# A change to a kernel

A Trainium2 kernel in raw Bass. Each change is traced through the code before it is run; then its result is given, and at the end why.

## The inputs

From the reference program:

~~~python
kernel_name = 'mk_decoder_preln_d1_seqx_r8_e34ec3'
~~~

The reference program's inputs, by name, type and shape:

~~~text
x: float32 [16, 128, 256]
ctx_512: float32 [16, 128, 64]
L0_attn_W_qkv: float32 [256, 3072]
L0_attn_W_out: float32 [2048, 256]
L0_attn_s: float32 [1, 8, 4]
L0_xattn_Wq: float32 [2048, 256]
L0_xattn_w_kc_q: float32 [16, 128, 192]
L0_xattn_w_kc_kv: float32 [16, 128, 64]
L0_xattn_W_qr: float32 [16, 192, 64]
L0_xattn_W_kr: float32 [16, 64, 64]
L0_xattn_Wo: float32 [256, 2048]
L0_ffn_router_w: float32 [8, 256]
L0_ffn_norm_w: float32 [256]
L0_ffn_gate_w: float32 [8, 256, 128]
L0_ffn_up_w: float32 [8, 256, 128]
L0_ffn_down_w: float32 [8, 128, 256]
~~~

## The kernel

This version passes the check below. Parts that the changes do not touch are left out, as marked.

~~~python
import numpy as np
import concourse.bass as bass
from concourse import mybir
from contextlib import ExitStack
F32 = mybir.dt.float32
ALU = mybir.AluOpType
ACT = mybir.ActivationFunctionType
AX = mybir.AxisListType
F32R = mybir.dt.float32r
P = 128
NB = 16
D = 256
DC = D // P
# ... lines 14 to 18 left out
SPLIT_OUT, SPLIT_FFN, NSPLIT = 6, 10, 16
# ... lines 20 to 24 left out
class Batch:
    def __init__(self, turn, c):
        self.turn, self.c = turn, c
    def __add__(self, k):
        return Batch(self.turn, self.c + k)
    def at(self, per, k):
        fixed = self.c * per + k
        return fixed if self.turn is None else self.turn * (2 * per) + fixed
    @property
    def parity(self):
        return self.c % 2
    def after(self, first):
        return self.turn is not None or self.c >= first
def decoder_layer(nc, x, ctx, wqkv, wout, sink, wqr_t, wkr_t, wkcq_t, wq, wkckv, wo_t, router, norm_w,
                  experts, ident, mask, rope, rope_c, tri, out):
    with ExitStack() as stack:
# ... lines 41 to 46 left out
        X = sb("X", [P, NB * D])
# ... lines 48 to 53 left out
        wout_sb = [sb(f"wout_{x}", [P, 16, D], F32R) for x in ("hi", "lo")]
# ... lines 55 to 61 left out
        KB16 = 16 * D * 4
        wkcq_sb = over("wkcq_sb", [96, 2, 16, P], F32, "big_w_hi", 0)
        wq_sb = over("wq_sb", [P, 16, D], F32, "big_w_hi", KB16)
        wo_sb = over("wo_sb", [P, 16, D], F32, "big_w_hi", 2 * KB16)
        fold_a = over("fold_a", [P, DC, 8, P], F32, "wout_hi", 0)
        fold_n = [over("fold_n_hi", [P, 8, D], F32R, "wout_hi", KB16 // 2),
                  over("fold_n_lo", [P, 8, D], F32R, "wout_lo", 0)]
# ... lines 69 to 78 left out
        xn = [sb(f"xn{i}", [P, D]) for i in range(2)]
# ... lines 80 to 126 left out
        score_ps = [bank("score_ps0"), bank("score_ps1")]
# ... lines 128 to 134 left out
        w_hi, w_lo = sem("w_hi"), sem("w_lo")
# ... lines 136 to 138 left out
        class Sems:
            def __init__(self, name, units, masked):
# ... lines 141 to 146 left out
                self.xn_t_ready = s("xn_t_ready")
                self.x_added = s("x_added")
                if units:
                    self.scored = s("scored")
                    self.peaked = s("peaked")
                    self.shift_ready = s("shift_ready")
                    self.exped = s("exped")
                    self.summed = s("summed")
                    self.inv_ready = s("inv_ready")
                    self.normed = s("normed")
                    self.p_turned = s("p_turned")
                    self.p_t0_ready = s("p_t0_ready")
                    self.p_t1_ready = s("p_t1_ready")
                    self.pv_done = s("pv_done")
                    self.o_hi = s("o_hi")
                    self.o_ready = s("o_ready")
                    self.o_used = s("o_used")
# ... lines 164 to 169 stand in the diff
        roped_done = sem("self_roped_done")
        qk_turned = sem("self_qk_turned")
        k_hi = sem("self_k_hi")
        q_hi = sem("self_q_hi")
        k_ready = sem("self_k_ready")
        q_ready = sem("self_q_ready")
        g_done, g_out = sem("fold_g_done"), sem("fold_g_out")
        b_done, b_out = sem("fold_b_done"), sem("fold_b_out")
        at_done, at_out = sem("fold_at_done"), sem("fold_at_out")
        a_done, a_out = sem("fold_a_done"), sem("fold_a_out")
        n_done, n_hi, n_out = sem("fold_n_done"), sem("fold_n_hi"), sem("fold_n_out")
        kv_copied = sem("cross_kv_copied")
# ... lines 182 to 219 left out
        def x_of(b):
            if b.turn is None:
                return X[:, b.c * D:(b.c + 1) * D]
            return X[:, bass.ds(b.turn * (2 * D) + b.c * D, D)]
        def loop(eng, body, first, last):
            with eng.Fori(first // 2, last // 2) as turn:
                for c in range(2):
                    body(Batch(turn, c))
# ... lines 228 to 231 left out
        CROSS_TURNS = [("kv", 0), ("p0", 0), ("p1", 0), ("ln", 1), ("p0", 1), ("p1", 1)]
        def turn_bank(turns, kind, u):
            return turn_ps[turns.index((kind, u)) % 2]
        def wait_turn_bank(eng, s, turns, b, kind, u, exists):
# ... lines 236 to 251 left out
            elif k == "ln":
                eng.wait_ge(s.xn_t_ready, b.at(1, 2 if s is A else 3))
# ... lines 254 to 267 left out
        def cross_exists(c, kind, u):
# ... lines 269 to 288 left out
        def _(sp):
            def load_chunk(k, src):
# ... lines 291 to 293 left out
                elif n >= NSTAGE:
                    before = n - NSTAGE if n - NSTAGE < SPLIT_FFN else n - NSTAGE - 1
                    sp.wait_ge(w_lo, before + 1)
                sp.dma_start(stage[n % NSTAGE][:], src).then_inc(ld_stage[n % NSTAGE], 16)
            x_v = x.rearrange("b s d -> s b d")
            X_v = X[:].rearrange("p (b d) -> p b d", d=D)
# ... lines 300 to 312 left out
            sp.wait_ge(w_lo, SPLIT_FFN + 1 - NSTAGE)
# ... lines 314 to 322 left out
            for k in range(SPLIT_FFN, NSPLIT):
                load_chunk(k, experts[:, k - SPLIT_FFN])
            def store(b):
                sp.wait_ge(F.x_added, b.at(1, 1))
# ... lines 327 to 331 left out
            loop(sp, store, 0, NB)
            sp.wait_ge(stored, 16 * NB)
        @block.tensor
        def _(pe):
# ... lines 336 to 341 left out
            def layernorm_turn(s, b, ps):
                pe.wait_ge(s.xn_ready, b.at(1, 1))
                for c in range(DC):
                    last = turn(ps[:, c * P:(c + 1) * P], xn[b.parity][:, c * P:(c + 1) * P])
                last.then_inc(s.ln_turned, 1)
            def scores(s, b, u, queries, keys):
                for half in range(2):
                    if b.after(1) or u:
                        pe.wait_ge(s.peaked, b.at(2 * s.U, 2 * u - 1 + half))
                    for m in (2 * half, 2 * half + 1):
                        last = product(score_ps[half][:, (m % 2) * D:(m % 2 + 1) * D],
                                       [q[:, m, :] for q in queries], keys, True, True)
                    last.then_inc(s.scored, 1)
            def turn_weights(s, b, u, turns, exists):
                pe.wait_ge(s.normed, b.at(s.U, u - 2 + 1))
                for j in range(2):
                    wait_turn_bank(pe, s, turns, b, f"p{j}", u, exists)
                    ps = turn_bank(turns, f"p{j}", u)
                    for m in range(4):
                        last = turn(ps[:, m * P:(m + 1) * P], probs[unit_buf(s, b, u - 2)][:, 2 * m + j, :])
                    last.then_inc(s.p_turned, 1)
# ... lines 363 to 371 left out
            def project_out(s, b, u, weights):
                first, w = (u - 3) % s.U == 0, (u - 3) % s.U
                pe.wait_ge(s.o_ready, b.at(s.U, u - 2))
                if first:
                    done = (u - 3) // s.U
                    if b.c + done > 0 or b.turn is not None:
                        pe.wait_ge(s.x_added, b.at(1, done))
                for m in range(4):
                    last = product(y_ps[:, 0:D], [o[:, m, :] for o in head_out[(u - 3) % 2]],
                                   [x[:, 4 * w + m, :] for x in weights], first and m == 0,
                                   w == s.U - 1 and m == 3)
                last.then_inc(s.o_used, 1)
            def project(b, seq, wait_load=False):
                if seq == 0:
                    pe.wait_ge(A.xn_t_ready, b.at(1, 1))
                if wait_load:
                    pe.wait_ge(w_lo, seq + 1)
# ... lines 389 to 406 left out
            def self_step(b, u, more=True, more2=True, filler=None):
# ... lines 408 to 412 left out
                first = b.turn is None and b.c == 0 and u == 0
                for tb, what in turned:
                    turn_qk(tb, what, b, u)
                if u == 0 and more:
                    wait_turn_bank(pe, A, SELF_TURNS, b, "ln", 0, self_exists)
                    layernorm_turn(A, b + 1, turn_bank(SELF_TURNS, "ln", 0))
                if b.after(1) or u >= 3:
                    weigh_self(b, u)
                for mb, what in made[:1]:
                    project(mb, PROJ.index(what), first)
                if b.after(1) or u >= 2:
                    turn_weights(A, b, u, SELF_TURNS, self_exists)
                for mb, what in made[1:]:
                    project(mb, PROJ.index(what), first)
                if filler:
                    filler()
                if b.after(1) or u >= 3:
                    if b.turn is None and b.c == 0:
                        pe.wait_ge(w_lo, SPLIT_FFN)
                    project_out(A, b, u, wout_sb)
            def self_batch(b, more=True, more2=True):
                for u in range(4):
                    self_step(b, u, more, more2)
            b0, before = Batch(None, 0), Batch(None, -1)
            pe.wait_ge(ld_ident, 16)
            layernorm_turn(A, b0, turn_bank(SELF_TURNS, "ln", 0))
# ... lines 439 to 447 left out
            loop(pe, self_batch, 2, NB - 2)
# ... lines 449 to 451 left out
            end = Batch(None, NB)
            def head(i, j):
                return 8 * (i // 4) + 4 * j + i % 4
            def fold_first(v):
                pe.wait_ge(A.peaked, 8 * NB - 1 + v)
                for m in range(4):
                    for c in range(2):
                        for j in range(2):
                            h = head(4 * v + m, j)
                            last = nc.tensor.matmul(score_ps[v][j * HD:(j + 1) * HD, m * P:(m + 1) * P],
# ... lines 462 to 470 left out
            def fold_third(t):
# ... lines 472 to 474 left out
                for i in range(2):
                    for j in range(2):
                        cols = slice(((2 * t + i) % 4) * P + j * HD, ((2 * t + i) % 4) * P + (j + 1) * HD)
                        last = nc.tensor.matmul(score_ps[t % 2][j * HD:(j + 1) * HD, i * D:(i + 1) * D],
# ... lines 479 to 481 left out
            def fold_last(t):
# ... lines 483 to 485 left out
                for c in range(DC):
                    for i in range(2):
                        last = turn(proj_ps[t % 2][:, (2 * c + i) * P:(2 * c + i + 1) * P],
                                    fold_at[t % 2][:, i * D + c * P:i * D + (c + 1) * P])
                last.then_inc(a_done, 1)
            def fold_out(t):
                if t >= 2:
                    pe.wait_ge(n_out, t - 1)
                for i in range(2):
                    for j in range(2):
                        h = head(2 * t + i, j)
                        last = nc.tensor.matmul(turn_ps[t % 2][j * HD:(j + 1) * HD, i * D:(i + 1) * D],
                                                wkckv_sb[:, h, :], wo_sb[:, h, :], start=True, stop=True)
                last.then_inc(n_done, 1)
            def turn_latents(b, step_b):
                pe.wait_ge(kv_copied, b.at(1, 1))
                wait_turn_bank(pe, C, CROSS_TURNS, step_b, "kv", 0, cross_exists)
                turn(turn_bank(CROSS_TURNS, "kv", 0)[:, 0:P],
# ... lines 504 to 509 left out
            for u, filler in enumerate(((fold_first, 1), (fold_second, 0))):
                weigh_self(end, u)
                turn_weights(A, end, u, SELF_TURNS, self_exists)
                filler[0](filler[1])
                project_out(A, end, u, wout_sb)
            weigh_self(end, 2)
# ... lines 516 to 518 left out
            project_out(A, end, 2, wout_sb)
            pe.wait_ge(A.p_t0_ready, 4 * NB)
            pe.wait_ge(A.p_t1_ready, 4 * NB)
            for t in range(1, 4):
                fold_third(t)
                fold_out(t - 1)
                fold_last(t - 1)
            fold_out(3)
            fold_last(3)
            pe.wait_ge(n_out, 4)
            layernorm_turn(C, b0, turn_bank(CROSS_TURNS, "ln", 1))
            turn_latents(b0, before)
            def latent_queries(b, u):
                if u == 0:
                    pe.wait_ge(C.xn_t_ready, b.at(1, 1))
                if b.after(1):
                    pe.wait_ge(cq_ready, b.at(2, u - 1))
                for m in range(4):
                    for c in range(DC):
                        last = nc.tensor.matmul(proj_ps[u][:, m * P:(m + 1) * P],
                                                fold_a[:, c, 4 * u + m, :], xn_tf[b.parity][:, c, :],
                                                start=(c == 0), stop=(c == DC - 1))
                last.then_inc(cq_done, 1)
            def weigh_cross(b, u):
# ... lines 543 to 549 stand in the diff
                scores(C, b, u, q_t[u], [k[:, 0].rearrange("p j k -> p (j k)") for k in k_bd[b.parity]])
                if u == 0 and more:
                    turn_latents(b + 1, b)
                if u == 1 and more2:
                    wait_turn_bank(pe, C, CROSS_TURNS, b, "ln", 1, cross_exists)
                    layernorm_turn(C, b + 2, turn_bank(CROSS_TURNS, "ln", 1))
                ahead = b.after(2) or (b.after(1) and u >= 1)
                if ahead:
                    weigh_cross(b, u)
                if more:
# ... lines 560 to 565 stand in the diff
                for u in range(2):
                    cross_step(b, u, more, more2)
            pe.wait_ge(a_out, 3)
            latent_queries(b0, 0)
            pe.wait_ge(a_out, 4)
            latent_queries(b0, 1)
            wait_turn_bank(pe, C, CROSS_TURNS, before, "ln", 1, cross_exists)
            layernorm_turn(C, b0 + 1, turn_bank(CROSS_TURNS, "ln", 1))
            cross_batch(b0)
# ... lines 575 to 585 stand in the diff
                layernorm_turn(F, b, pv_ps[:, P:3 * P])
            def experts_in(b, half):
                cols = slice(half * 512, (half + 1) * 512)
                if b.after(1):
                    pe.wait_ge(silu_ready, b.at(2, half - 1))
                for c in range(DC):
                    last = product(score_ps[half][:], [t[:, c, :] for t in xn_t[b.parity]],
                                   [w[:, c, cols] for w in gate_sb], c == 0, c == DC - 1)
                last.then_inc(gate_done, 1)
                if b.after(1):
                    pe.wait_ge(hidden_ready, b.at(2, half - 1))
                for c in range(DC):
                    last = product(proj_ps[half][:], [t[:, c, :] for t in xn_t[b.parity]],
                                   [w[:, c, cols] for w in up_sb], c == 0, c == DC - 1)
                last.then_inc(up_done, 1)
# ... lines 601 to 607 left out
            def experts_out(b, half):
                pe.wait_ge(h_t_ready, b.at(2, half + 1))
                if half == 0 and b.after(1):
                    pe.wait_ge(F.x_added, b.at(1, 0))
                for e in range(4):
                    last = product(y_ps[:, 0:D], [t[:, e, :] for t in hidden_t[half]],
                                   [w[:, 4 * half + e, :] for w in down_sb], half == 0 and e == 0,
                                   half == 1 and e == 3)
                last.then_inc(down_done, 1)
            def ffn_batch(b, more=True, first=False):
                pe.wait_ge(F.xn_t_ready, b.at(1, 1))
                for c in range(DC):
                    last = product(pv_ps[:, 0:8], [t[:, c, :] for t in xn_t[b.parity]],
                                   [w[:, c, :] for w in router_w], c == 0, c == DC - 1)
                last.then_inc(logit_done, 1)
                if not first:
                    experts_in(b, 0)
                if b.after(1):
                    turn_hidden(b + -1, 1)
# ... lines 627 to 642 stand in the diff
            ffn_batch(b0, first=True)
            ffn_batch(b0 + 1)
            loop(pe, ffn_batch, 2, NB - 2)
            ffn_batch(Batch(None, NB - 2))
            ffn_batch(Batch(None, NB - 1), False)
            turn_hidden(Batch(None, NB - 1), 1)
            experts_out(Batch(None, NB - 1), 0)
            experts_out(Batch(None, NB - 1), 1)
        @block.vector
        def _(dve):
            steps = [0]
            def then(ins):
# ... lines 655 to 670 left out
            def deviations(s, group, first, last):
                dve.wait_ge(s.stats, last)
                for b in range(first, last):
                    ins = nc.vector.bn_aggr(ln_mv[:, b, :], ln_st[:, b * 6:(b + 1) * 6])
                then(ins)
                cols = slice(first, last)
# ... lines 677 to 680 left out
            def layernorm(s, b):
                p = b.parity
                if b.turn is None:
                    mean, rs = ln_mv[:, b.c, 0:1], ln_rs[:, b.c:b.c + 1]
                else:
                    mean = ln_mv[:].rearrange("p b k -> p (b k)")[:, bass.ds(b.turn * 4 + b.c * 2, 1)]
                    rs = ln_rs[:, bass.ds(b.turn * 2 + b.c, 1)]
                if b.after(2):
                    dve.wait_ge(s.ln_turned, b.at(1, -1))
                nc.vector.tensor_scalar(xn[p][:], x_of(b), mean, rs, ALU.subtract, ALU.mult)\
                    .then_inc(s.xn_ready, 1)
            def peaks(s, b, u, between):
# ... lines 693 to 695 left out
                for half in range(2):
                    dve.wait_ge(s.scored, b.at(2 * s.U, 2 * u + half + 1))
                    nc.vector.memset(gate_keeper[:, 2 * buf + half:2 * buf + half + 1], 0.0)
                    for i in range(4):
                        h = 4 * half + i
                        start = sink_sb[:, 8 * u + h:8 * u + h + 1] if s.masked else MASKED
                        last = nc.vector.tensor_tensor_reduce(
                            out=probs[buf][:, h, :], in0=score_ps[half][:, i * P:(i + 1) * P],
                            in1=mask_sb[:], scale=1.0, scalar=start,
                            op0=ALU.add, op1=ALU.max, accum_out=peak[:, buf, h:h + 1])
                    last.then_inc(s.peaked, 1)
                    cols = slice(4 * half, 4 * half + 4)
                    dve.wait_ge(s.peaked, b.at(2 * s.U, 2 * u + half + 1))
                    last = nc.vector.tensor_scalar(neg_peak[:, buf, cols], peak[:, buf, cols], -1.0, None,
                                                   ALU.mult)
                    if s.masked:
                        last = nc.vector.tensor_tensor(
# ... lines 713 to 733 left out
            def split(k):
                dve.wait_ge(w_hi, k + 1)
                hi, lo = split_place(k)
                low_half(lo, stage[staged(k) % NSTAGE][:], hi).then_inc(w_lo, 1)
            def take_tokens(s, b, ps):
                dve.wait_ge(s.xn_t_hi, b.at(1, 1))
                hi, lo = xn_t[b.parity]
                low_half(flat(lo), ps, flat(hi)).then_inc(s.xn_t_ready, 1)
# ... lines 742 to 745 left out
            def add_residual(s, b):
                dve.wait_ge(s.o_used, b.at(s.U, s.U))
                nc.vector.tensor_tensor(x_of(b), y_ps[:, 0:D], x_of(b), ALU.add).then_inc(s.x_added, 1)
# ... lines 749 to 775 left out
            def self_step(b, u, more=True, more2=True):
                _, rotated, turned = self_inputs(b, u, more)
                def low_halves():
                    for tb, what in turned:
                        take_qk(tb, what, u)
                    if u == 0 and more:
                        take_tokens(A, b + 1, turn_bank(SELF_TURNS, "ln", 0)[:, 0:D])
# ... lines 783 to 793 left out
                if u == 1 and more2:
                    layernorm(A, b + 2)
# ... lines 796 to 803 left out
            def self_batch(b, more=True, more2=True):
                for u in range(4):
                    self_step(b, u, more, more2)
# ... lines 807 to 811 left out
            layernorm(A, b0)
            layernorm(A, b0 + 1)
            split(0)
            take_tokens(A, b0, turn_bank(SELF_TURNS, "ln", 0)[:, 0:D])
# ... lines 816 to 832 left out
            loop(dve, self_batch, 2, NB - 2)
            self_batch(Batch(None, NB - 2), True, False)
            self_batch(Batch(None, NB - 1), False, False)
            end = Batch(None, NB)
# ... lines 837 to 839 left out
            def fold_out(t):
                dve.wait_ge(n_hi, t + 1)
                hi, lo = [flat(n)[:, t * 512:(t + 1) * 512] for n in fold_n]
                low_half(lo, turn_ps[t % 2][:], hi).then_inc(n_out, 1)
            def fold_a_out(t):
                dve.wait_ge(a_done, t + 1)
                nc.vector.tensor_copy(fold_a[:, :, 2 * t:2 * t + 2, :],
                                      proj_ps[t % 2][:].rearrange("p (c i k) -> p c i k", c=DC, i=2))\
                    .then_inc(a_out, 1)
            take_heads(A, end, 0)
            take_weights(A, end, 0, SELF_TURNS)
            statistics_after(A, C, end + -2)
            take_heads(A, end, 1)
            take_weights(A, end, 1, SELF_TURNS)
            fold_b_out(0)
            take_heads(A, end, 2)
# ... lines 856 to 869 stand in the diff
                dve.wait_ge(cq_hi, b.at(2, u + 1))
                hi, lo = q_t[u]
                low_half(flat(lo), proj_ps[u][:], flat(hi)).then_inc(cq_ready, 1)
            def take_latents(b):
                dve.wait_ge(kv_t_hi, b.at(1, 1))
                hi, lo = k_bd[b.parity]
                ps = turn_bank(CROSS_TURNS, "kv", 0)
                low_half(lo[0:HD, 0, 0, :], ps[0:HD, 0:P], hi[0:HD, 0, 0, :])
                low_half(lo[HD:P, 0, 1, :], ps[HD:P, 0:P], hi[HD:P, 0, 1, :]).then_inc(kv_t_ready, 1)
            def cross_step(b, u, more=True, more2=True):
                def low_halves():
                    if u == 0:
                        if more:
                            take_latents(b + 1)
                        take_queries(b, 1)
                    elif more:
                        take_queries(b + 1, 0)
                    if b.after(2) or (b.after(1) and u >= 1):
                        take_heads(C, b, u)
                if u == 1 and b.after(2):
                    add_residual(C, b + -2)
                peaks(C, b, u, low_halves)
                if b.after(1):
                    take_weights(C, b, u, CROSS_TURNS)
                if u == 0 and more2:
                    layernorm(C, b + 2)
                inverse_sums(C, b, u)
                if u == 1 and b.after(2):
                    statistics_after(C, F, b + -2)
            def cross_batch(b, more=True, more2=True):
                for u in range(2):
                    cross_step(b, u, more, more2)
# ... lines 902 to 912 stand in the diff
                then(nc.vector.tensor_tensor(ln_var[:, cols], ln_mv[:, cols, 1], ln_rs[:, cols], ALU.mult))
                then(nc.vector.tensor_tensor(ln_var[:, cols], ln_var[:, cols], ln_rs[:, cols], ALU.mult))
                nc.vector.tensor_scalar(ln_var[:, cols], ln_var[:, cols], RMS_EPS, None, ALU.add)\
# ... lines 916 to 921 stand in the diff
                                        ALU.mult).then_inc(rw_ready, 1)
            dve.wait_ge(rw_ready, 2)
            nc.vector.tensor_copy(router_w[0][:], router_f[:]).then_inc(rw_ready, 1)
# ... lines 925 to 937 stand in the diff
            statistics_after(C, F, end + -1)
            def router(b):
                p = b.parity
                k = [0]
                rs = (rms_rs[:, b.c:b.c + 1] if b.turn is None else
                      rms_rs[:, bass.ds(b.turn * 2 + b.c, 1)])
                def then(ins):
                    k[0] += 1
                    ins.then_inc(r_step, 1)
                    dve.wait_ge(r_step, b.at(RSTEPS, k[0]))
                dve.wait_ge(logit_done, b.at(1, 1))
                nc.vector.tensor_scalar(r_log[:], pv_ps[:, 0:8], rs, None, ALU.mult).then_inc(logit_read, 1)
# ... lines 950 to 968 left out
            def expert_act(b, half):
# ... lines 970 to 972 left out
                nc.vector.scalar_tensor_tensor(out=gate_s[half], in0=gate_t[half], scalar=1.0,
                                               in1=score_ps[half][:], op0=ALU.add, op1=ALU.mult)\
# ... lines 975 to 980 left out
                for e in range(4):
                    cols = slice(e * P, (e + 1) * P)
                    last = nc.vector.scalar_tensor_tensor(
# ... lines 984 to 991 left out
            def ffn_residual(b):
                dve.wait_ge(down_done, b.at(2, 2))
                nc.vector.tensor_tensor(x_of(b), y_ps[:, 0:D], x_of(b), ALU.add).then_inc(F.x_added, 1)
            def ffn_batch(b, more=True, more2=True):
                router(b)
                expert_act(b, 0)
                if b.after(1):
                    take_hidden(b + -1, 1)
                if more:
                    take_tokens(F, b + 1, pv_ps[:, P:3 * P])
                if more2:
                    layernorm(F, b + 2)
                expert_act(b, 1)
                take_hidden(b, 0)
# ... lines 1006 to 1012 stand in the diff
            ffn_batch(Batch(None, NB - 1), False, False)
            take_hidden(Batch(None, NB - 1), 1)
            ffn_residual(Batch(None, NB - 1))
        @block.scalar
        def _(act):
            def split(k):
                wait_staged(act, staged(k))
                nc.scalar.activation(split_place(k)[0], stage[staged(k) % NSTAGE][:], ACT.Copy).then_inc(w_hi, 1)
            def take_tokens(s, b, ps):
                act.wait_ge(s.ln_turned, b.at(1, 1))
                if s is C:
                    nc.scalar.activation(flat(xn_tf[b.parity]), ps, ACT.Copy).then_inc(s.xn_t_ready, 1)
                else:
                    nc.scalar.activation(flat(xn_t[b.parity][0]), ps, ACT.Copy).then_inc(s.xn_t_hi, 1)
# ... lines 1027 to 1050 left out
            def roots(group, cols):
                act.wait_ge(var_ready, group + 1)
                nc.scalar.activation(ln_std[:, cols], ln_var[:, cols], ACT.Sqrt).then_inc(std_ready, 1)
            def fetch_exp_table(k):
                nc.scalar.activation(table_keeper[:, k:k + 1], ident_sb[:, 0:1], ACT.Exp)
# ... lines 1056 to 1086 left out
            def self_step(b, u, more=True, more2=True):
# ... lines 1088 to 1095 left out
                if u == 0 and more:
                    if b.after(1):
                        act.wait_ge(projected, b.at(NPROJ, 0))
                    take_tokens(A, b + 1, turn_bank(SELF_TURNS, "ln", 0)[:, 0:D])
# ... lines 1100 to 1107 left out
                if b.turn is None and (b.c, u) == (1, 1):
                    roots(2, slice(4, NB))
            def self_batch(b, more=True, more2=True):
                for u in range(4):
                    self_step(b, u, more, more2)
            b0 = Batch(None, 0)
            roots(0, slice(0, 2))
            split(0)
            take_tokens(A, b0, turn_bank(SELF_TURNS, "ln", 0)[:, 0:D])
# ... lines 1117 to 1122 left out
            roots(1, slice(2, 4))
            fetch_exp_table(0)
# ... lines 1125 to 1132 left out
            loop(act, self_batch, 2, NB - 2)
            self_batch(Batch(None, NB - 2), True, False)
            self_batch(Batch(None, NB - 1), False, False)
            end = Batch(None, NB)
            def fold_g_out(v):
                act.wait_ge(g_done, v + 1)
                nc.scalar.activation(fold_g[v], score_ps[v][:], ACT.Copy).then_inc(g_out, 1)
            def fold_at_out(t):
                act.wait_ge(at_done, t + 1)
                if t >= 2:
                    act.wait_ge(a_done, t - 1)
                nc.scalar.activation(fold_at[t % 2], score_ps[t % 2][:], ACT.Copy).then_inc(at_out, 1)
            def fold_out(t):
                act.wait_ge(n_done, t + 1)
                nc.scalar.activation(flat(fold_n[0])[:, t * 512:(t + 1) * 512], turn_ps[t % 2][:], ACT.Copy)\
                    .then_inc(n_hi, 1)
            for u in range(2):
                fold_g_out(u)
                take_heads(A, end, u)
                take_weights(A, end, u, SELF_TURNS)
# ... lines 1153 to 1163 stand in the diff
            def take_latents(b):
                act.wait_ge(kv_turned, b.at(1, 1))
                if b.after(2):
                    act.wait_ge(C.scored, b.at(4, -4))
                ps = turn_bank(CROSS_TURNS, "kv", 0)
                nc.scalar.activation(k_bd[b.parity][0][0:HD, 0, 0, :], ps[0:HD, 0:P], ACT.Copy)
                nc.scalar.activation(k_bd[b.parity][0][HD:P, 0, 1, :], ps[HD:P, 0:P], ACT.Copy)\
                    .then_inc(kv_t_hi, 1)
            def take_queries(b, u):
                act.wait_ge(cq_done, b.at(2, u + 1))
                if b.after(1):
                    act.wait_ge(C.scored, b.at(4, 2 * (u - 2) + 2))
                nc.scalar.activation(flat(q_t[u][0]), proj_ps[u][:], ACT.Copy)\
                    .then_inc(cq_hi, 1)
            def cross_step(b, u, more=True, more2=True):
                def between():
                    if b.after(1):
                        take_weights(C, b, u, CROSS_TURNS)
                if u == 0 and more:
                    take_latents(b + 1)
                if u == 1 and more2:
                    act.wait_ge(cq_done, b.at(2, 2))
                    take_tokens(C, b + 2, turn_bank(CROSS_TURNS, "ln", 1)[:, 0:D])
                if b.after(2) or (b.after(1) and u >= 1):
                    take_heads(C, b, u)
                exponentials(C, b, u, between)
                if more:
                    take_queries(b + 1, u)
                k = split_in(b, u, 0)
                if k:
                    split(k)
            def cross_batch(b, more=True, more2=True):
                for u in range(2):
                    cross_step(b, u, more, more2)
            take_tokens(C, b0, turn_bank(CROSS_TURNS, "ln", 1)[:, 0:D])
            take_latents(b0)
            take_queries(b0, 0)
            take_queries(b0, 1)
            take_tokens(C, b0 + 1, turn_bank(CROSS_TURNS, "ln", 1)[:, 0:D])
# ... lines 1203 to 1217 stand in the diff
                    act.wait_ge(up_done, b.at(2, -2))
                take_tokens(F, b, pv_ps[:, P:3 * P])
            def gate_tanhs(b, half):
                act.wait_ge(gate_done, b.at(2, half + 1))
                if b.after(1):
                    act.wait_ge(silu_ready, b.at(2, half - 1))
                nc.scalar.activation(gate_t[half], score_ps[half][:], ACT.Tanh, scale=0.5)\
                    .then_inc(gate_tanh, 1)
            def take_hidden(b, half):
                act.wait_ge(h_turned, b.at(2, half + 1))
                if b.after(1):
                    act.wait_ge(down_done, b.at(2, half - 1))
                nc.scalar.activation(flat(hidden_t[half][0]), turn_ps[half][:], ACT.Copy).then_inc(h_t_hi, 1)
            def ffn_batch(b, more=True):
                act.wait_ge(r_arg_ready, b.at(1, 1))
                if b.after(1):
                    act.wait_ge(r_ready, b.at(1, 0))
                nc.scalar.activation(r_exp[:], r_arg[:], ACT.Exp).then_inc(r_exped, 1)
                gate_tanhs(b, 0)
                if b.after(1):
                    take_hidden(b + -1, 1)
                if more:
                    ffn_tokens(b + 1)
# ... lines 1241 to 1248 stand in the diff
            ffn_batch(Batch(None, NB - 1), False)
            take_hidden(Batch(None, NB - 1), 1)
        @block.gpsimd
        def _(pool):
            def normalise(s, b, u):
                buf = unit_buf(s, b, u)
                pool.wait_ge(s.inv_ready, b.at(s.U, u + 1))
                nc.gpsimd.tensor_tensor(probs[buf][:], probs[buf][:],
                                        inv_sum[:, buf, :][:, :, None].to_broadcast([P, 8, P]), ALU.mult)\
                    .then_inc(s.normed, 1)
            def add_rotated(b, what):
                r = ROPED.index(what)
# ... lines 1261 to 1263 left out
                for t in range(2):
                    last = nc.gpsimd.tensor_tensor(dst[:, :, t, :], rot_a[buf][:, :, t, :],
                                                   rot_b[buf][:, :, 1 - t, :], ALU.add)
                last.then_inc(roped_done, 1)
            def split(k):
                pool.wait_ge(w_hi, k + 1)
                pool.wait_ge(w_lo, k)
                hi, lo = split_place(k)
                nc.gpsimd.tensor_tensor(lo, stage[staged(k) % NSTAGE][:], hi.bitcast(F32), ALU.subtract)\
                    .then_inc(w_lo, 1)
# ... lines 1274 to 1290 left out
            pool.dma_start(X[:].rearrange("p (b d) -> p b d", d=D)[:, 4:NB],
# ... lines 1292 to 1296 left out
            loop(pool, self_batch, 2, NB - 2)
            self_batch(Batch(None, NB - 2))
            self_batch(Batch(None, NB - 1), False)
            end = Batch(None, NB)
            normalise(A, end, -1)
# ... lines 1302 to 1328 left out
            def cross_step(b, u, more2=True):
                if b.after(1) or u:
                    normalise(C, b, u - 1)
                if u == 0:
                    copy_values(b)
                elif more2:
                    copy_keys(b + 2)
                k = split_in(b, u, 1)
                if k:
                    split(k)
            def cross_batch(b, more2=True):
                for u in range(2):
                    cross_step(b, u, more2)
# ... lines 1342 to 1344 left out
            cross_batch(b0)
            cross_batch(b0 + 1)
            loop(pool, cross_batch, 2, NB - 2)
            cross_batch(Batch(None, NB - 2), False)
            cross_batch(Batch(None, NB - 1), False)
            normalise(C, end, -1)
# ... lines 1351 to 1362 left out
def _layouts(x, ctx_512, L0_attn_W_qkv, L0_attn_W_out, L0_attn_s, L0_xattn_Wq, L0_xattn_w_kc_q,
# ... lines 1364 to 1367 left out
    wq = L0_attn_W_qkv[:, :2048].reshape(D, 4, 2, 4, HD).transpose(0, 1, 3, 2, 4).reshape(D, 4, 512)
# ... lines 1369 to 1371 left out
    wout = L0_attn_W_out.reshape(4, 2, 4, HD, D).transpose(0, 2, 1, 3, 4).reshape(2048, D)
# ... lines 1373 to 1384 left out
    inward = lambda w: rows(w.transpose(1, 0, 2).reshape(D, 1024))
# ... lines 1386 to 1395 left out
def kernel(**inputs):
# ... lines 1397 to 1404 left out
    args["out"] = nc.dram_tensor("out_y", (NB, P, D), F32, kind="ExternalOutput").ap()
    decoder_layer(nc, **args)
    return run_bass_kernel_spmd(nc, [arrays], core_ids=[0]).results[0]["out_y"]
~~~

## The check

Each version is built for the chip and then run in the instruction-level simulator with its race detector on. The run must end, and the outputs must be finite and agree with the reference within bounds. A version can fail by a data race, a semaphore race, a deadlock, NaN or inf, wrong values, a read of memory that it has not written, or a refusal by the build. The simulator fills memory that was never written with NaN and refuses most reads of bytes that still belong to an earlier tile.

## Change 1, to the kernel above

~~~diff
--- before.py
+++ after.py
@@ -164,6 +164,7 @@
         A = Sems("self", 4, True)
         C = Sems("cross", 2, False)
         F = Sems("ffn", 0, False)
+        EARLY = NB - 4
         projected = sem("self_projected")
         proj_out = sem("self_proj_out")
         rot_done = sem("self_rot_done")
@@ -543,7 +544,7 @@
                 vb = b + (-1 if u else -2)
                 pe.wait_ge(v_copied, vb.at(1, 1))
                 weigh_values(C, b, u, lambda j: v_n[vb.parity][:, 0, :])
-            def cross_step(b, u, more=True, more2=True):
+            def cross_step(b, u, more=True, more2=True, filler=None):
                 pe.wait_ge(cq_ready, b.at(2, u + 1))
                 if u == 0:
                     pe.wait_ge(kv_t_ready, b.at(1, 1))
@@ -560,6 +561,8 @@
                     latent_queries(b + 1, u)
                 if b.after(1):
                     turn_weights(C, b, u, CROSS_TURNS, cross_exists)
+                if filler:
+                    filler()
                 if ahead:
                     project_out(C, b, u, fold_n)
             def cross_batch(b, more=True, more2=True):
@@ -575,11 +578,7 @@
             cross_batch(b0 + 1)
             loop(pe, cross_batch, 2, NB - 2)
             cross_batch(Batch(None, NB - 2), True, False)
-            cross_batch(Batch(None, NB - 1), False, False)
-            for u in range(2):
-                weigh_cross(end, u)
-                turn_weights(C, end, u, CROSS_TURNS, cross_exists)
-                project_out(C, end, u, fold_n)
+            cross_step(Batch(None, NB - 1), 0, False, False)
             def ffn_turn(b):
                 if b.after(1):
                     pe.wait_ge(logit_read, b.at(1, 0))
@@ -627,16 +626,27 @@
                     experts_out(b + -1, 0)
                 if more:
                     ffn_turn(b + 1)
-                experts_in(b, 1)
+                if not first:
+                    experts_in(b, 1)
                 turn_hidden(b, 0)
                 if b.after(1):
                     experts_out(b + -1, 1)
-            pe.wait_ge(C.peaked, 4 * NB)
-            layernorm_turn(F, b0, score_ps[1][:, 0:D])
-            pe.wait_ge(w_lo, NSPLIT)
-            pe.wait_ge(F.xn_t_ready, 1)
+            def first_tokens():
+                pe.wait_ge(C.peaked, 4 * NB)
+                layernorm_turn(F, b0, score_ps[1][:, 0:D])
+            def first_products():
+                pe.wait_ge(w_lo, NSPLIT)
+                pe.wait_ge(F.xn_t_ready, 1)
+                experts_in(b0, 0)
+            cross_step(Batch(None, NB - 1), 1, False, False, first_tokens)
+            for u in range(2):
+                weigh_cross(end, u)
+                turn_weights(C, end, u, CROSS_TURNS, cross_exists)
+                if u == 1:
+                    first_products()
+                project_out(C, end, u, fold_n)
             weigh_cross(end + 1, 0)
-            experts_in(b0, 0)
+            experts_in(b0, 1)
             project_out(C, end + 1, 0, fold_n)
             pe.wait_ge(rw_ready, 4)
             pe.wait_ge(C.x_added, NB)
@@ -856,14 +866,11 @@
             fold_b_out(1)
             add_residual(A, end + -1)
             statistics_after(A, C, end + -1)
-            for t in range(2):
-                fold_out(t)
-                fold_a_out(t)
             deviations(C, 3, 0, NB)
             nc.vector.memset(mask_sb[:], 0.0).then_inc(zeroed, 1)
             layernorm(C, b0)
             layernorm(C, b0 + 1)
-            for t in range(2, 4):
+            for t in range(0, 4):
                 fold_out(t)
                 fold_a_out(t)
             def take_queries(b, u):
@@ -902,11 +909,6 @@
             dve.wait_ge(zeroed, 2)
             take_latents(b0)
             take_queries(b0, 0)
-            cross_batch(b0)
-            cross_batch(b0 + 1)
-            loop(dve, cross_batch, 2, NB - 2)
-            cross_batch(Batch(None, NB - 2), True, False)
-            cross_batch(Batch(None, NB - 1), False, False)
             def ffn_deviations(group, first, last):
                 cols = slice(first, last)
                 deviations(F, group, first, last)
@@ -916,6 +918,15 @@
                     .then_inc(var_ready, 1)
                 dve.wait_ge(var_ready, group + 2)
                 inverse_root(group + 1, cols, rms_rs)
+            cross_batch(b0)
+            cross_batch(b0 + 1)
+            loop(dve, cross_batch, 2, NB - 2)
+            cross_step(Batch(None, NB - 2), 0, True, False)
+            ffn_deviations(4, 0, EARLY)
+            layernorm(F, b0)
+            layernorm(F, b0 + 1)
+            cross_step(Batch(None, NB - 2), 1, True, False)
+            cross_batch(Batch(None, NB - 1), False, False)
             dve.wait_ge(ld_ffn, 16 * 3)
             for c in range(DC):
                 nc.vector.tensor_scalar(router_f[:, c, :], router_sb[:, c, :], norm_sb[:, c:c + 1], None,
@@ -925,13 +936,11 @@
             dve.wait_ge(rw_ready, 3)
             low_half(router_w[1][:], router_f[:], router_w[0][:]).then_inc(rw_ready, 1)
             for u in range(2):
+                if u == 0:
+                    take_tokens(F, b0, score_ps[1][:, 0:D])
                 take_heads(C, end, u)
                 take_weights(C, end, u, CROSS_TURNS)
             add_residual(C, end + -2)
-            ffn_deviations(4, 0, NB - 2)
-            layernorm(F, b0)
-            layernorm(F, b0 + 1)
-            take_tokens(F, b0, score_ps[1][:, 0:D])
             statistics_after(C, F, end + -2)
             take_heads(C, end + 1, 0)
             add_residual(C, end + -1)
@@ -1006,7 +1015,7 @@
                 if b.after(1):
                     ffn_residual(b + -1)
             ffn_batch(b0)
-            ffn_deviations(6, NB - 2, NB)
+            ffn_deviations(6, EARLY, NB)
             ffn_batch(b0 + 1)
             loop(dve, ffn_batch, 2, NB - 2)
             ffn_batch(Batch(None, NB - 2), True, False)
@@ -1153,11 +1162,11 @@
             take_heads(A, end, 2)
             fold_at_out(0)
             fold_at_out(1)
+            roots(3, slice(0, NB))
+            fetch_exp_table(1)
             fold_out(0)
             fold_at_out(2)
             fold_out(1)
-            roots(3, slice(0, NB))
-            fetch_exp_table(1)
             fold_at_out(3)
             fold_out(2)
             fold_out(3)
@@ -1203,15 +1212,16 @@
             cross_batch(b0)
             cross_batch(b0 + 1)
             loop(act, cross_batch, 2, NB - 2)
-            cross_batch(Batch(None, NB - 2), True, False)
+            cross_step(Batch(None, NB - 2), 0, True, False)
+            roots(4, slice(0, EARLY))
+            roots(5, slice(0, EARLY))
+            fetch_exp_table(2)
+            cross_step(Batch(None, NB - 2), 1, True, False)
             cross_batch(Batch(None, NB - 1), False, False)
+            take_tokens(F, b0, score_ps[1][:, 0:D])
             for u in range(2):
                 take_heads(C, end, u)
                 take_weights(C, end, u, CROSS_TURNS)
-            roots(4, slice(0, NB - 2))
-            roots(5, slice(0, NB - 2))
-            fetch_exp_table(2)
-            take_tokens(F, b0, score_ps[1][:, 0:D])
             take_heads(C, end + 1, 0)
             def ffn_tokens(b):
                 if b.after(2):
@@ -1241,8 +1251,9 @@
                 gate_tanhs(b, 1)
                 take_hidden(b, 0)
             ffn_batch(b0)
-            roots(6, slice(NB - 2, NB))
-            roots(7, slice(NB - 2, NB))
+            roots(6, slice(EARLY, NB))
+            roots(7, slice(EARLY, NB))
+            fetch_exp_table(3)
             ffn_batch(b0 + 1)
             loop(act, ffn_batch, 2, NB - 2)
             ffn_batch(Batch(None, NB - 2))
~~~

### Trace

1. Hunks in order.
- `EARLY = NB - 4` = 12.
- PE `cross_step` gains `filler`, run between `turn_weights` and `project_out`.
- PE tail: batch 15 is unrolled. `layernorm_turn(F, b0, score_ps[1])` becomes the filler of step (15,1). `experts_in(b0,0)` (score_ps[0], proj_ps[0]) goes before the last-but-one `project_out`. `experts_in(b0,1)` (score_ps[1], proj_ps[1]) leaves `ffn_batch(b0)`.
- DVE fold: `fold_out`/`fold_a_out` 0 and 1 now follow `deviations(C,3,..)`, the mask memset and two layernorms.
- DVE cross tail: `ffn_deviations(4, 0, 12)` and `layernorm(F, 0/1)` (xn[0], xn[1]) run between steps (14,0) and (14,1). `take_tokens(F,b0)` precedes `take_heads(C,end,0)`. Group 6 covers columns 12..15.
- ACT: `roots(3)` and `fetch_exp_table(1)` move before `fold_out(0)`. `roots(4)`/`roots(5)` and fetch 2 follow step (14,0). `take_tokens(F,b0)` precedes `take_heads(C,end,0)`. `fetch_exp_table(3)` is new.

2. Fold phase: can `roots(3)` ahead of `fold_out(0)` close a cycle? ACT reaches it after `fold_at_out(1)`, so after PE's `fold_third(1)`. It then waits `var_ready` 4 from DVE `deviations(C,3,0,NB)`. DVE gets there after `add_residual(A, end + -1)`, which needs o_used 4*16 = 64, given by PE's `project_out(A, end, 2)`, issued before `fold_third(1)`. DVE no longer does a `fold_out` first, so it does not need ACT's `n_hi`. DVE's root then needs `std_ready` from this same `roots(3)`. No arrow returns to a later fold step. The waits at the head of `fold_third` and `fold_last` are left out.

3. Rest of the fold: PE runs third(1), out(0), last(0), third(2), out(1), last(1), third(3), out(2) with `n_out` >= 1. ACT runs out(0), at_out(2) needing a_done 1, out(1), at_out(3). DVE runs fold_out(0), fold_a_out(0), fold_out(1) and so on, in index order. Each waits only on lower or equal indices in the printed lines. The mask memset follows every masked `peaks` on the same engine. `layernorm(C, b0)` needs no fold result.

4. Does `ffn_deviations(4, 0, 12)` have its statistics? `deviations` waits `s.stats` >= 12. DVE step (13,1) issues `statistics_after(C, F, b + -2)` for batch 11, so batches 0..11 have been counted, exactly 12. Batch 12 comes at (14,1). The count matches `EARLY`.

5. Are ln_mv and ln_rs still in use by C? The last `layernorm(C, b + 2)` is batch 15, at DVE step (13,0); (14,0) has `more2=False`. These arrays are read by DVE alone in the printed lines, and the last reader precedes in its FIFO the batch 11 statistics of (13,1), whose count, `s.stats` >= 12, `deviations` waits for before it writes them.

6. Can DVE and ACT block each other there? DVE in the deviations waits for `roots(4)`, which follows ACT step (14,0). That step needs DVE's peaks of (14,0), already issued, and `take_queries(15,0)` with cq_done 31. PE's `latent_queries(15,0)` needs cq_ready 29, given by DVE's `take_queries(14,0)` at (13,1). The matching `roots(5)` needs var_ready 6, which DVE gives after the first root. Both sequences meet in order; a possible ACT `split` waits on a load, whose chain is SP, ACT and Pool, not this DVE step.

7. xn overwrite: `layernorm(F,b0)` and `(F,b0+1)` skip the `ln_turned` wait because `b.after(2)` is false. Who last read xn[1]? PE's `layernorm_turn(C, 15)`, in PE step (13,1). DVE's peaks at (14,0) waited for `C.scored` of unit (14,0), whose matmuls PE issues later. The Trainium skill's tensor-engine page says matmuls complete in program order, so that increment covers the transpose. xn[0], turned for batch 14 at (12,1), is covered the same way.

8. `first_tokens` at (15,1): PE waits `C.peaked` 4*16 = 64 while project_out(15,1) is still ahead. DVE's peaks(15,1) needs the scores (issued), `add_residual(13)` needing o_used 28, which is unit 27, `project_out` of (15,0), and `take_heads(15,1)` following `weigh_cross(15,1)`. All stand before the filler. F.xn_ready 1 came at (14,0). The transpose writes score_ps[1] only after both halves were read.

9. Token hand-over: ACT `take_tokens` waits F.ln_turned 1, then DVE's waits xn_t_hi 1 and gives xn_t_ready 1. ACT and DVE both do this before `take_heads(C,end,0)`. PE's `weigh_cross(end,0)` is after the filler, so nothing the tokens need sits behind the heads. `ld_ffn` 48, waited by DVE earlier, depends on SP's loads, partly left out; the order of that wait against the heads is unchanged.

10. `first_products` after `turn_weights(end,1)`: w_lo 16 comes from ACT and Pool splits placed in cross steps, none behind the end heads on the printed lines. score_ps[0] is free by peaked 64. proj_ps[0] was last read for `take_queries(15,0)`, and step (15,1) waited cq_ready 32. DVE then waits for `project_out(end,0)` with o_used 30 for batch 14, issued earlier. `project_out(end,1)` waits x_added 15, given by that residual. No cycle.

11. `experts_in(b0,1)`: score_ps[1] held the tokens; F.xn_t_ready 1 was waited already, so both readers are done. proj_ps[1] is covered by cq_ready 32. Bank conflict with `gate_tanhs(b0,0)`? That reads score_ps[0], a different bank. Counts gate_done and up_done still go 1, 2.

12. A lost implication: `ffn_tokens(2)` waits up_done 2, which formerly followed the router product on xn_t[0]; now the router product of batch 0 comes later. Is xn_t[0] overwritten under it? ACT's `ffn_batch(1)` first waits r_arg_ready 2, from router(1), after logit_done 2, and that PE product is later than router product 0. Covered, also by F.ln_turned 3. Similarly `layernorm(F,2)` waits ln_turned 1.

13. Group 6: columns 12..15 are prepared after DVE `ffn_batch(b0)`, whose `layernorm(F,2)` uses column 2. Batch 12 is normalised at `ffn_batch(10)`, router(12) later still. F.stats reaches 16 beforehand through batches 13, 14, 15. ACT's roots(6), (7) use the same slice.

14. `fetch_exp_table(3)` writes `table_keeper[:, 3:4]`. Columns 0..2 were used before; its declaration is left out, so whether column 3 exists cannot be settled here. As an instruction it equals the earlier ones. Reading `ident_sb` is long loaded. Overlay places of xn_t and rms_rs are also left out.

15. Weighing: the riskiest access in print is the early overwrite of xn[1], closed by the wait on `s.scored` inside peaks(14,0); next is the score_ps[1] reuse, closed by `pe.wait_ge(F.xn_t_ready, 1)`. No fault appears in the printed lines. The remaining doubt is the width of `table_keeper` and unseen overlays. The forecast is a pass.

Verdict before the run: it passes the check (chance of passing: 77 in 100).

### Result

The version passed the check.

## Why change 1 passed

A near version deadlocked:

~~~text
DeadlockException: Deadlock detected!
simulate(): machine quiescent with 40 timeline(s) still parked — deadlock:
  core 0 I-105: parked on SemWait { wait: SyncWait { sync_type: semaphore, id: 113, ant_name: Some("w_lo"), wait_mode: sem_ge_imm, wait_value: Some(11), wait_reg: None }, receive_overhead_ns: 0 }
  core 0 I-1892: parked on SemWait { wait: SyncWait { sync_type: semaphore, id: 183, ant_name: Some("fold_n_out"), wait_mode: sem_ge_imm, wait_value: Some(1), wait_reg: None }, receive_overhead_ns: 29 }
[cut]
~~~

From that version to this one (the hunks that bear on the fault; 11 others are left out):

~~~diff
--- before.py
+++ after.py
@@ -857,12 +867,9 @@
             add_residual(A, end + -1)
             statistics_after(A, C, end + -1)
-            for t in range(0, 1):
-                fold_out(t)
-                fold_a_out(t)
             deviations(C, 3, 0, NB)
             nc.vector.memset(mask_sb[:], 0.0).then_inc(zeroed, 1)
             layernorm(C, b0)
             layernorm(C, b0 + 1)
-            for t in range(1, 4):
+            for t in range(0, 4):
                 fold_out(t)
                 fold_a_out(t)
~~~

The easiest place to break is the handshake at the end of the fold, where both engines are reordered. ACT now runs `roots(3, slice(0, NB))` before `fold_out(0)`, and `roots` waits `var_ready` 4. That increment comes from DVE's `deviations(C, 3, 0, NB)`. DVE's `fold_out(0)` waits `n_hi` 1, which only ACT's `fold_out(0)` gives. So DVE must reach `deviations` before any `fold_out`; `for t in range(0, 4):` placed after it, with no fold loop before it, ensures that.

The near version differs there. Its DVE runs `for t in range(0, 1):` with `fold_out(t)` ahead of `deviations(C, 3, 0, NB)`, while ACT's order is the same as here. DVE then waits for `n_hi` 1 behind ACT's `roots(3)`, and ACT waits for DVE. PE issues `fold_out(0)` and `fold_out(1)`, then `fold_out(2)` waits `n_out` for `t - 1` = 1: the message's `fold_n_out` wait at 1. The `w_lo` wait at 11 is likely a later victim, since split 10 would follow in the cross steps.

The kernel before the change had `fold_out(0)` and `fold_out(1)` ahead of `roots(3)` on ACT, which matched DVE's early folds. The rule is from the code: in-order engines must meet mutual waits in a compatible order.

The trace in hindsight. The forecast was right. Step 2 decided it: "DVE no longer does a fold_out first, so it does not need ACT's `n_hi`" is the exact arrow that closes the near version's cycle.

Step 13 leaves one batch out of its count: "F.stats reaches 16 beforehand through batches 13, 14, 15". After the first 12, batches 12 to 15 are still to come, four of them; batch 12 is counted at (14,1), as step 4 has it.

Step 15 puts the early write of xn[1] first; the run shows the fold order was the place that broke next door.

Steps 2, 3, 6 and 14 lean on left-out lines: fold heads, the load waits behind `split`, the width of `table_keeper`. The pass settles these for the simulator; a chip run is not run.

To carry over. When a change moves a wait for another engine's result ahead of work that this other engine also waits for, lay the two engines' orders side by side and check that the producer reaches its increment without needing the moved work.
